# A change to a kernel

A Trainium2 kernel in raw Bass. Each change is traced through the code before it is run; then its result is given, and at the end why.

## The inputs

From the reference program:

~~~python
kernel_name = 'mk_macaron_d1_jaxref_r8_3975e0'
_drawn_inputs = setup_inputs
def setup_inputs(seed: int=0):
    np.random.seed(seed)
    _w = jnp.asarray
    def _L0_attn_setup():
        import jax, jax.numpy as jnp
        import numpy as np
        HEADS = 16
        KV_HEADS = 4
        DIM_HEAD = 128
        DIM = 256
        ROPE_BASE = 10000.0
        def rotate_half(t):
            t1, t2 = jnp.split(t, 2, axis=-1)
            return jnp.concatenate((-t2, t1), axis=-1)
        def apply_rotary(t, cos, sin):
            return t * cos + rotate_half(t) * sin
        key = jax.random.key(seed)
        ks = jax.random.split(key, 6)
        b, n = (4, 128)
        s = 1.0 / np.sqrt(DIM)
        x = jax.random.normal(ks[0], (b, n, DIM), dtype=jnp.float32)
        Wq = jax.random.normal(ks[1], (DIM, HEADS * DIM_HEAD), dtype=jnp.float32) * s
        Wk = jax.random.normal(ks[2], (DIM, KV_HEADS * DIM_HEAD), dtype=jnp.float32) * s
        Wv = jax.random.normal(ks[3], (DIM, KV_HEADS * DIM_HEAD), dtype=jnp.float32) * s
        Wo = jax.random.normal(ks[4], (HEADS * DIM_HEAD, DIM), dtype=jnp.float32) * s
        head_scale = 1.0 + 0.02 * jax.random.normal(ks[5], (1, HEADS, 1, 1), dtype=jnp.float32)
        return {'x': x, 'Wq': Wq, 'Wk': Wk, 'Wv': Wv, 'Wo': Wo, 'head_scale': head_scale}
    _L0_attn_in = _L0_attn_setup()
    def _L0_ffn_setup():
        import jax, jax.numpy as jnp
        import numpy as np
        D_MODEL = 256
        D_EXPERT = 1024
        EPS = 1e-08
        def ternary_quant(w):
            scale = jnp.mean(jnp.abs(w)) + EPS
            q = jnp.clip(jnp.round(w / scale), -1.0, 1.0) * scale
            return w + jax.lax.stop_gradient(q - w)
        key = jax.random.key(seed)
        k_x, k_up, k_gate, k_down = jax.random.split(key, 4)
        std_in = 1.0 / np.sqrt(D_MODEL)
        std_exp = 1.0 / np.sqrt(D_EXPERT)
        return {'x': jax.random.normal(k_x, (4, 256, D_MODEL), dtype=jnp.float32), 'W_up': jax.random.normal(k_up, (D_EXPERT, D_MODEL), dtype=jnp.float32) * std_in, 'W_gate': jax.random.normal(k_gate, (D_EXPERT, D_MODEL), dtype=jnp.float32) * std_in, 'W_down': jax.random.normal(k_down, (D_MODEL, D_EXPERT), dtype=jnp.float32) * std_exp}
    _L0_ffn_in = _L0_ffn_setup()
    _d = {'L0_attn_x': _L0_attn_in['x'], 'L0_attn_Wq': _L0_attn_in['Wq'], 'L0_attn_Wk': _L0_attn_in['Wk'], 'L0_attn_Wv': _L0_attn_in['Wv'], 'L0_attn_Wo': _L0_attn_in['Wo'], 'L0_attn_head_scale': _L0_attn_in['head_scale'], 'L0_ffn_W_up': _L0_ffn_in['W_up'], 'L0_ffn_W_gate': _L0_ffn_in['W_gate'], 'L0_ffn_W_down': _L0_ffn_in['W_down']}
    _x0 = _d['L0_attn_x']
    _d['L0_attn_x'] = jax.random.normal(jax.random.fold_in(jax.random.key(seed), 1), (16, 256, 256), dtype=_x0.dtype)
    del _x0
    return _d
def setup_inputs(seed=0):
    import zlib
    import numpy as np
    out = dict(_drawn_inputs(seed))
    spreads = {}
    factors = {}
    for name, (base, spread) in spreads.items():
        noise = np.random.default_rng([zlib.crc32(name.encode()), seed]).standard_normal(out[name].shape)
        drawn = base * np.exp(spread * noise) if base else spread * noise
        out[name] = jnp.asarray(drawn.astype(out[name].dtype))
    for name, factor in factors.items():
        out[name] = (out[name] * factor).astype(out[name].dtype)
    return out
~~~

## The kernel

This version passes the check below. Parts that the changes do not touch are left out, as marked.

~~~python
from contextlib import ExitStack
import numpy as np
import concourse.bass as bass
from concourse import mybir
F32 = mybir.dt.float32
F16 = mybir.dt.float16
BF16 = mybir.dt.bfloat16
ALU = mybir.AluOpType
ACT = mybir.ActivationFunctionType
AX = mybir.AxisListType
BATCH, SEQ, D = 16, 256, 256
HEADS, KV, DH = 16, 4, 128
E = 1024
TOK = BATCH * SEQ
P = 128
DC = D // P
FC = E // P
TILE = 512
# ... lines 19 to 25 stand in the diff
WTOP = 1024.0
QS = 2.0 ** -7
VS = 2.0 ** -8
PS = 2.0 ** 12
HSC = 2.0 ** -5
MASKED = -1e36
def program(nc, x, wq, wk, wv, wo, hscale, wu, wg, wd, cos_t, sin_t, out):
    ctx = ExitStack()
    with ctx:
        def sb(name, shape, dt):
            return ctx.enter_context(nc.sbuf_tensor(name, shape, dt))
        def pb(name):
            return ctx.enter_context(nc.psum_tensor(name, [P, 512], F32))
        def sem(name):
            return ctx.enter_context(nc.semaphore(name))
        X = sb("X", [P, TOK // P * D], F32)
        XH = sb("XH", [P, DC, TOK], F16)
        XL = sb("XL", [P, DC, TOK], F16)
        TU = sb("TU", [P, DC, E], F16)
        TG = sb("TG", [P, DC, E], F16)
        TD = sb("TD", [P, FC, D], F16)
        WQH, WQL = (sb(n, [P, DC, HEADS * DH], F16) for n in ("WQH", "WQL"))
        WKH, WKL = (sb(n, [P, DC, KV * DH], F16) for n in ("WKH", "WKL"))
        WVH, WVL = (sb(n, [P, DC, KV * DH], F16) for n in ("WVH", "WVL"))
        WOH, WOL = (sb(n, [P, HEADS, D], F16) for n in ("WOH", "WOL"))
        ARENA = sb("ARENA", [P, 8192], F32)
# ... lines 52 to 61 stand in the diff
            return (a.bitcast(dt) if dt is not F32 else a).rearrange("p (b n) -> p b n", b=b)
        SG, H32 = pieces(0, 1024, F32, 2), pieces(1024, 2048, F32, 2)
        HH, HL = pieces(2048, 3072, F16, 4), pieces(3072, 4096, F16, 4)
        XN = pieces(6144, 7168, F32, 4)
# ... lines 66 to 68 left out
        VH, VL = pieces(5120, 5376, F16, 2), pieces(5376, 5632, F16, 2)
        EX = SCR[:, 5632:7168].rearrange("p (b h n) -> p b h n", b=2, h=2)
# ... lines 71 to 76 left out
        MV = sb("MV", [P, 4, 2], F32)
        VE = sb("VE", [P, 4], F32)
        RSTD = sb("RSTD", [P, 4], F32)
# ... lines 80 to 85 stand in the diff
        FREC = sb("FREC", [P, 4], F32)
        SU16 = sb("SU16", [P, 1], F32)
        CS = sb("CS", [P, 1], F32)
        CY0 = sb("CY0", [P, 1], F32)
        CY = sb("CY", [P, 1], F32)
        PMAX = sb("PMAX", [P, 8], F32)
        AMAX = sb("AMAX", [P, 8], F32)
# ... lines 93 to 95 left out
        AFAC = sb("AFAC", [P, 4], F32)
# ... lines 97 to 100 left out
        NM = sb("NM", [P, 2, 4], F32)
        RS = sb("RS", [P, 2, 4], F32)
        RI = sb("RI", [P, 2, 4], F32)
# ... lines 104 to 116 stand in the diff
        ln_st, ln_mv, ln_ve, ln_rs, ln_xn, ln_t, ln_xh, ln_xl = (
            sem("ln_" + n) for n in ("stats", "meanvar", "vareps", "rstd", "xn", "turned", "xh", "xl"))
        ff = [{n: sem(f"{n}_{l}") for n in ("u_done", "g_done", "silu_done", "h_done", "hh_done", "hl_done",
                                            "down_done", "y_done", "x_done")} for l in range(2)]
        out_done = sem("out_done")
        proj, swap, mul, add, qk_hi, qk_lo, v_hi, v_lo = (
# ... lines 123 to 127 left out
        w_done, x2, a_st, a_mv, a_ve, a_rs, a_xn, a_xh, a_xl = (
            sem("at_" + n) for n in ("wo_done", "x2", "stats", "meanvar", "vareps", "rstd", "xn", "xh", "xl"))
        xv = x.rearrange("b (t p) d -> p (b t) d", p=P)
        ov = out.rearrange("b (t p) d -> p (b t) d", p=P)
        XV = X[:, :].rearrange("p (j d) -> p j d", d=D)
        def wait(eng, s, value):
            if not isinstance(value, int) or value > 0:
                eng.wait_ge(s, value)
        def wait_alone(eng, s, value):
            if not isinstance(value, int):
                value = eng.to_reg(value)
                eng.wait_ge(consts, 4)
# ... lines 140 to 155 stand in the diff
            body(0)
            body(1)
            with eng.Fori(2, BATCH) as b:
                body(b)
            body(BATCH)
        def turned_rows(j):
            return 2 * STEPS + 2 * j
        def for_tiles(eng, body):
            body(0)
            with eng.Fori(1, TILES) as n:
                body(n)
        block = ctx.enter_context(nc.Block())
        @block.sync
        def _(sp):
            sp.dma_start(RU, wu.rearrange("(c p) e -> p c e", p=P)).then_inc(ffn_raw[0], 16)
# ... lines 171 to 181 stand in the diff
            sp.wait_ge(out_done, 16 * TILES)
        @block.gpsimd
        def _(gp):
            gp.memset(NEGHALF[:, :], -0.5).then_inc(neghalf, 1)
            gp.memset(IDF[:, :], 0.0).then_inc(consts, 1)
            gp.memset(MASK[:, :], 0.0).then_inc(consts, 1)
            gp.wait_ge(consts, 2)
            gp.affine_select(out=IDF[:, :], in_=IDF[:, :], compare_op=ALU.not_equal, fill=1.0, base=0,
# ... lines 190 to 198 stand in the diff
                gp.tensor_scalar(VE[:, :], MV[:, :, 1], 1.0 / LNS ** 2, EPS / LNS ** 2, ALU.mult, ALU.add).then_inc(ln_ve, 1)
                gp.wait_ge(ln_ve, q + 1)
                gp.tensor_tensor(RSTD[:, :], VE[:, :], NEGHALF[:, :], ALU.pow).then_inc(ln_rs, 1)
            def ffn(layer, n, jobs):
                s = ff[layer]
# ... lines 204 to 211 stand in the diff
                wait(gp, qk_lo, r - 1)
                gp.wait_ge(mul, r + 1)
                gp.tensor_tensor(QK[:, m, :], M1[:, m, :], M2[:, m, :], ALU.add).then_inc(add, 1)
            def rope_lo(r, m, hi, lo):
                gp.wait_ge(qk_hi, r + 1)
# ... lines 217 to 229 left out
            def batch(b):
                for i in range(PAIRS):
                    g, k = divmod(i, 4)
                    u, t = 2 * b + g, PAIRS * b + i
                    r, m = 5 * u + 1 + k, (5 * g + 1 + k) % 2
# ... lines 235 to 240 stand in the diff
                    if real(b, i, 0):
                        if k == 0:
                            rope_lo(r - 1, 1 - m, KH[:, g, :], KL[:, g, :])
# ... lines 244 to 271 stand in the diff
                    j = FC * n + f
                    act.wait_ge(s["u_done"], j + 1)
                    wait(act, s["h_done"], j - 1)
                    act.activation(SG[:, f % 2, :], UB[f % 2][:, :], ACT.Silu, scale=SU16[:, 0:1]).then_inc(s["silu_done"], 1)
# ... lines 276 to 284 stand in the diff
                        for c in range(DC):
# ... lines 286 to 311 stand in the diff
                wait(act, add, r - 1)
                for d, s in ((0, 64), (64, 0)):
                    last = act.copy(M2[d:d + 64, m, :], bk[s:s + 64, :])
                last.then_inc(swap, 1)
            def batch(b):
                for i in range(PAIRS):
                    g, k = divmod(i, 4)
                    u, t = 2 * b + g, PAIRS * b + i
                    if real(b, i, 0):
# ... lines 321 to 328 stand in the diff
                        wait(act, pt_t, 2 * e - 2)
                        for hh in range(2):
                            act.wait_ge(mx, 2 * e + hh + 1)
                            for blk, (lo, hi) in enumerate(BLOCKS):
# ... lines 333 to 336 left out
                    if real(b, i, 4):
# ... lines 338 to 340 left out
                        act.mul(OH[:, h:h + 2 * SEQ], OB[:, :], 1.0 / PS).then_inc(oh, 1)
                    if k == 3 and real(b, i, 0):
# ... lines 343 to 350 stand in the diff
                            e = t - 3
                            act.wait_ge(pt_t, 2 * e + hh + 1)
                            wait(act, o_done, e - 1)
                            act.copy(PH[:, (i - 3) % 2, hh, :], TB[hh][:, 0:384]).then_inc(p_hi, 1)
                        elif rows:
# ... lines 356 to 358 left out
                    if real(b, i, 0):
                        if k == 0:
                            act.wait_ge(add, r)
                            wait(act, s_done, 8 * u - 8)
                            act.copy(KH[:, g, :], QK[:, 1 - m, :]).then_inc(qk_hi, 1)
# ... lines 364 to 393 stand in the diff
                        last = pe.matmul(GB[f % 2][:, :], TG[:, c, f * P:(f + 1) * P], xs[:, c, cols],
                                         start=a + c == 0, stop=a + c == 2)
                last.then_inc(s["g_done"], 1)
            def down(layer, n, f):
                s = ff[layer]
                j = FC * n + f
# ... lines 400 to 407 stand in the diff
                                         TD[:, f, :], start=f == 0 and a == 0 and sub % 2 == 0,
                                         stop=f == FC - 1 and a == 1, skip_group_check=True)
                last.then_inc(s["down_done"], 1)
            def ffn(layer, n, jobs, prev):
                for f in range(FC):
                    up(layer, n, f)
                    if f >= 2:
# ... lines 415 to 438 stand in the diff
                    last = pe.matmul(dst, l(c), r(c), start=start and x == 0, stop=stop and x == len(todo) - 1,
                                     skip_group_check=True)
                return last
            def project_qk(dst, wh, wl, h0, b):
                cols = bass.ds(b * SEQ, SEQ)
# ... lines 444 to 498 left out
            def output(b, i):
                pe.wait_ge(ol, PAIRS * (b - 1) + i + 1)
                if i == 0:
                    wait(pe, x2, 2 * (b - 1))
                for h in (2 * i, 2 * i + 1):
                    for j in range(2):
                        rows = slice(h * SEQ + j * P, h * SEQ + (j + 1) * P)
                        last = pairs(WB[:, j * 256:(j + 1) * 256], lambda c: OH[:, rows], lambda c: OL[:, rows],
                                     lambda c: WOH[:, h, :], lambda c: WOL[:, h, :], 1, h == 0 and j == 0, h == HEADS - 1 and j == 1)
                if i == PAIRS - 1:
                    last.then_inc(w_done, 1)
            def batch(b):
                for i in range(PAIRS):
                    g, k = divmod(i, 4)
                    u, t = 2 * b + g, PAIRS * b + i
                    unit = lambda lag: 2 * b + (i - lag) // 4
# ... lines 515 to 528 stand in the diff
                        project_v(PJ[1], b, g)
                    if real(b, i, 3):
# ... lines 531 to 545 stand in the diff
        def _(ve):
            def stats(q, tile):
                for s in range(SUB):
                    ve.bn_stats(ST[:, s, :], X[:, bass.ds(tile * (SUB * D) + s * D, D)]).then_inc(ln_st, 1)
# ... lines 550 to 566 stand in the diff
                for sub in range(SUB):
                    rows = X[:, bass.ds(tile * (SUB * D) + sub * D, D)]
                    ve.scalar_tensor_tensor(rows, YB[sub // 2][:, (sub % 2) * D:(sub % 2 + 1) * D], CY[:, 0:1], rows,
# ... lines 570 to 576 stand in the diff
                    ve.wait_ge(s["g_done"], j + 1)
# ... lines 578 to 620 stand in the diff
                ve.wait_ge(a_sc_dve, 1)
                ve.tensor_tensor(AMG[:, 1:3], AM4[:, 1:3], AM4[:, 1:3], ALU.max)
                ve.tensor_tensor(AMG[:, 0:1], AM4[:, 0:1], AMAX[:, 4:5], ALU.max)
                ve.tensor_tensor(AMG[:, 3:4], AM4[:, 3:4], AMAX[:, 5:6], ALU.max).then_inc(a_sc_dve, 1)
                ve.wait_ge(a_sc_dve, 2)
                ve.reciprocal(AREC[:, :], AMG[:, :])
                ve.tensor_tensor(SCQ0[:, :], AMG[:, 0:1], AMG[:, 1:2], ALU.mult)
                ve.tensor_tensor(CW0[:, :], AMG[:, 2:3], AMG[:, 3:4], ALU.mult).then_inc(a_sc_dve, 1)
                ve.wait_ge(a_sc_dve, 3)
# ... lines 630 to 671 stand in the diff
                ve.wait_ge(swap, r + 1)
                two = lambda a: a.rearrange("p (h n) -> p h n", h=2)
                for dst, src, tb in ((M1[:, m, :], bk[:, :], COS), (M2[:, m, :], M2[:, m, :], SIN)):
                    last = ve.tensor_tensor(two(dst), two(src), tb[:, :].unsqueeze(1).to_broadcast([P, 2, SEQ]), ALU.mult)
                last.then_inc(mul, 1)
            def batch(b):
                for i in range(PAIRS):
# ... lines 679 to 681 left out
                    if i == 0 and ends(b) is not None:
# ... lines 683 to 688 stand in the diff
                            wait_alone(ve, s_done, 2 * e + hh + 1)
                            for blk, (lo, hi) in enumerate(BLOCKS):
                                c = 2 * hh + blk
                                last = ve.tensor_tensor_reduce(SBK[hh][:, lo:hi], SBK[hh][:, lo:hi], MASK[:, 256 - (hi - lo):256],
                                                               SCQ[:, 0:1], 3e38, ALU.add, ALU.min, NM[:, par, c:c + 1])
# ... lines 694 to 708 stand in the diff
                        ve.scalar_tensor_tensor(OL[:, h:h + 2 * SEQ], OB[:, :], 1.0 / PS, OH[:, h:h + 2 * SEQ],
                                                ALU.mult, ALU.subtract).then_inc(ol, 1)
# ... lines 711 to 716 left out
                    for hh in range(2):
                        if i in (2, 3) and ends(b) is not None:
                            ve.wait_ge(a_xh, 4 * ends(b) + 2 * (i - 2) + hh + 1)
                        if real(b, i, 3):
                            ve.wait_ge(p_hi, 2 * (t - 3) + hh + 1)
                            par = (i - 3) % 2
                            ve.tensor_tensor(PL[:, par, hh, :], TB[hh][:, 0:384], PH[:, par, hh, :], ALU.subtract).then_inc(p_lo, 1)
                        if i in (2, 3) and ends(b) is not None:
# ... lines 725 to 730 stand in the diff
                    rows = X[:, bass.ds(e * (2 * D) + j * D, D)]
                    ve.scalar_tensor_tensor(rows, WB[:, j * 256:(j + 1) * 256], CW[:, 0:1], rows, ALU.mult, ALU.add).then_inc(x2, 1)
            def rows_stats(e):
                for j in range(2):
                    wait_alone(ve, x2, 2 * e + j + 1)
# ... lines 736 to 748 left out
            def last_rows(f):
                if f == 1:
                    rows_center(BATCH - 1)
                if f in (3, 5):
                    for c in range(DC):
                        rows_lo(BATCH - 1, (f - 3) // 2, c)
# ... lines 755 to 763 stand in the diff
    ang = (np.arange(SEQ, dtype=np.float32)[None, :] * inv[:, None]).astype(np.float32)
# ... lines 765 to 786 left out
~~~

## The check

Each version is built for the chip and then run in the instruction-level simulator with its race detector on. The run must end, and the outputs must be finite and agree with the reference within bounds. A version can fail by a data race, a semaphore race, a deadlock, NaN or inf, wrong values, a read of memory that it has not written, or a refusal by the build. The simulator fills memory that was never written with NaN and refuses most reads of bytes that still belong to an earlier tile. The race detector takes semaphore waits and drains, with what follows from them, as order. Queue order serves between TensorE's matmuls and transposes, except in the row-tile case below; on another engine it does not order a compute instruction's write after an earlier compute instruction's read, whatever the distance. It also counts as data races, when nothing orders them, two engines on one PSUM bank and 32-partition quadrant, reads included; two matmuls from different row tiles of one tiling mode into one bank and quadrant; and two Pool instructions in which different Q7 cores both read or both write the same 16 partitions, the cores being counted from each operand's start partition. A wait on an engine's compute instruction covers its earlier compute instructions. Most reads of SBUF or PSUM bytes last written under another tensor's name are refused, padding included.

## Change 1, to the kernel above

~~~diff
--- before.py
+++ after.py
@@ -19,7 +19,6 @@
 TILES = TOK // TILE
 SUB = TILE // P
 PAIRS = HEADS // 2
-UNITS = 2 * BATCH
 STEPS = BATCH * PAIRS
 EPS = 1e-5
 LNS = 16.0
@@ -52,10 +51,11 @@
         RQ, RO = ARENA[:, 0:4096], ARENA[:, 4096:8192]
         OH = ARENA[:, 0:2048].bitcast(F16)
         OL = ARENA[:, 2048:4096].bitcast(F16)
+        XN7 = ARENA[:, 4096:5120].rearrange("p (b n) -> p b n", b=4)
         IDF = sb("IDF", [P, P], F32)
         MASK = sb("MASK", [P, 2 * P], F32)
         SCR = sb("SCR", [P, 9216], F32)
-        RU, RG, RD = (SCR[:, i * 2048:(i + 1) * 2048] for i in range(3))
+        RU, RG, RD = X[:, 4096:6144], X[:, 6144:8192], SCR[:, 4096:6144]
         RK, RV = SCR[:, 7168:8192], SCR[:, 8192:9216]
         def pieces(lo, hi, dt, b):
             a = SCR[:, lo:hi]
@@ -80,6 +80,7 @@
         NEGHALF = sb("NEGHALF", [P, 4], F32)
         HS = sb("HS", [P, HEADS], F32)
         PSUMS = sb("PSUMS", [P, 4], F32)
+        FTOT = sb("FTOT", [P, 4], F32)
         FSC = sb("FSC", [P, 4], F32)
         FHALF = sb("FHALF", [P, 4], F32)
         FNEG = sb("FNEG", [P, 4], F32)
@@ -104,13 +105,14 @@
         bank = [pb(f"bank{i}") for i in range(8)]
         UB, GB, YB, TB = bank[0:2], bank[2:4], bank[4:6], bank[6:8]
         PJ, SBK, OB, WB = bank[0:2], bank[2:4], bank[4], bank[5]
-        xin = [sem(f"x_in{i}") for i in range(3)]
+        xin = [sem(f"x_in{i}") for i in range(4)]
         ffn_raw = [sem(f"ffn_raw{i}") for i in range(3)]
         attn_raw, hs_in, tab_in = sem("attn_raw"), sem("hs_in"), sem("tab_in")
         consts = sem("consts_ready")
         neghalf = sem("neghalf_ready")
-        f_part_act = sem("f_partial_gate")
-        f_part, f_tot, f_sc, tern_a, tern = (sem(n) for n in ("f_partial", "f_total", "f_scales", "tern_cmp", "ternary_ready"))
+        f_part = [sem(f"f_partial{i}") for i in range(3)]
+        tern = [sem(f"ternary_ready{i}") for i in range(3)]
+        f_tot, f_sc, tern_a = (sem(n) for n in ("f_total", "f_scales", "tern_cmp"))
         a_sc_dve = sem("a_scale_steps")
         hs_mul, a_part, a_tot, a_sc = sem("wo_head_scaled"), sem("a_partial"), sem("a_total"), sem("a_scales")
         w_hi, w_ready = sem("w_hi"), sem("attn_weights_ready")
@@ -140,16 +142,19 @@
             eng.wait_ge(s, value)
         BLOCKS = ((0, 128), (128, 384))
         flat = lambda a: a[:, :, :].rearrange("p c n -> p (c n)")
-        CUTS = [(RK, WKH, WKL, 0, 1), (RV, WVH, WVL, 0, 2)] + [(RQ, WQH, WQL, o, 0) for o in range(0, 4096, 1024)]
-        CUTS += [(RO, WOH, WOL, o, 3) for o in range(0, 4096, 1024)]
+        CUTS = [(RQ, WQH, WQL, 1024, 0), (RK, WKH, WKL, 256, 1), (RV, WVH, WVL, 256, 2), (RO, WOH, WOL, 1024, 3)]
+        CUT0 = 3
+        TERNARY = {-1: [(0, 0), (1, 0)], 0: [(0, 1), (1, 1)], 1: [(2, 0), (0, 2)], 2: [(1, 2), (2, 1)], 3: [(0, 3)],
+                   4: [(1, 3)], 5: [(2, 2)], 6: [(2, 3)]}
+        TERN_ORDER = [q for f in TERNARY for q in TERNARY[f]]
         def real(b, i, lag):
             return not isinstance(b, int) or 0 <= PAIRS * b + i - lag < STEPS
         def ln_jobs(n):
             if isinstance(n, int) and n == 0:
-                return (1, 1), None
+                return [(3, 1, 1)]
             if isinstance(n, int) and n == TILES - 1:
-                return None, (2 * n, n - 1)
-            return (2 * n, n + 1), (2 * n + 1, n - 1)
+                return [(4, 2 * n, n - 1)]
+            return [(0, 2 * n, n + 1), (4, 2 * n + 1, n - 1)]
         def ends(b):
             return None if isinstance(b, int) and not 0 <= b - 2 < BATCH else b - 2
         def batches(eng, body):
@@ -171,11 +176,14 @@
             sp.dma_start(RG, wg.rearrange("(c p) e -> p c e", p=P)).then_inc(ffn_raw[1], 16)
             sp.dma_start(RD, wd.rearrange("(c p) d -> p c d", p=P)).then_inc(ffn_raw[2], 16)
             sp.dma_start(XV[:, 4:8, :], xv[:, 4:8, :]).then_inc(xin[1], 16)
-            sp.dma_start(RO, wo.rearrange("(h p) d -> p h d", p=P)).then_inc(attn_raw, 16)
+            sp.dma_start(XV[:, 8:12, :], xv[:, 8:12, :]).then_inc(xin[2], 16)
             sp.dma_start(RK, wk.rearrange("(c p) e -> p c e", p=P)).then_inc(attn_raw, 16)
             sp.dma_start(RV, wv.rearrange("(c p) e -> p c e", p=P)).then_inc(attn_raw, 16)
             sp.dma_start(RQ, wq.rearrange("(c p) e -> p c e", p=P)).then_inc(attn_raw, 16)
-            sp.dma_start(XV[:, 8:32, :], xv[:, 8:32, :]).then_inc(xin[2], 16)
+            sp.dma_start(RO, wo.rearrange("(h p) d -> p h d", p=P)).then_inc(attn_raw, 16)
+            sp.wait_ge(tern[0], 4)
+            sp.wait_ge(tern[1], 4)
+            sp.dma_start(XV[:, 12:32, :], xv[:, 12:32, :]).then_inc(xin[3], 16)
             with sp.Fori(0, TILES) as n:
                 sp.wait_ge(ff[1]["x_done"], n * SUB + SUB)
                 sp.dma_start(ov[:, bass.ds(n * SUB, SUB), :], XV[:, bass.ds(n * SUB, SUB), :]).then_inc(out_done, 16)
@@ -190,9 +198,6 @@
                              pattern=[[-1, P]], channel_multiplier=1).then_inc(consts, 1)
             gp.affine_select(out=MASK[:, P:2 * P], in_=MASK[:, P:2 * P], compare_op=ALU.is_ge, fill=MASKED, base=0,
                              pattern=[[-1, P]], channel_multiplier=1).then_inc(consts, 1)
-            gp.wait_ge(f_part, 2)
-            gp.wait_ge(f_part_act, 1)
-            gp.partition_all_reduce(FSC[:, 0:3], PSUMS[:, 0:3], P, bass.bass_isa.ReduceOp.add).then_inc(f_tot, 1)
             def rstd(q):
                 wait(gp, ln_xn, 4 * q)
                 wait_alone(gp, ln_mv, 4 * q + 4)
@@ -204,8 +209,12 @@
                 for f in range(FC):
                     gp.wait_ge(s["hh_done"], FC * n + f + 1)
                     gp.tensor_tensor(HL[:, f % 4, :], H32[:, f % 2, :], HH[:, f % 4, :], ALU.subtract).then_inc(s["hl_done"], 1)
-                    if f in (0, 4) and jobs[f // 4]:
-                        rstd(jobs[f // 4][0])
+                    for f0, q, _ in jobs:
+                        if f == f0:
+                            rstd(q)
+                    if layer == 0 and isinstance(n, int) and (n, f) == (2, 3):
+                        gp.wait_ge(a_part, 6)
+                        gp.partition_all_reduce(AMAX[:, 0:6], PMAX[:, 0:6], P, bass.bass_isa.ReduceOp.max).then_inc(a_tot, 1)
                     if layer == 1 and isinstance(n, int) and n == 0 and f == 0:
                         rows_rstd(BATCH - 1)
             def rope_add(r, m):
@@ -235,6 +244,8 @@
                     if real(b, i, 0):
                         if k == 0:
                             rope_add(r - 1, 1 - m)
+                        if isinstance(b, int) and b + i == 0:
+                            gp.wait_ge(ff[0]["down_done"], FC * TILES)
                         rope_add(r, m)
                     if real(b, i, 2):
                         norm(t - 2, i % 2)
@@ -244,28 +255,30 @@
                         rope_lo(r, m, QH[:, i % 2, :], QL[:, i % 2, :])
                     if i == 0 and ends(b) is not None:
                         rows_rstd(ends(b))
+                    if isinstance(b, int) and (b, i) == (0, 2):
+                        rstd(2 * TILES - 1)
             gp.wait_ge(neghalf, 1)
             rstd(0)
-            ffn(0, 0, ln_jobs(0))
-            gp.wait_ge(a_part, 6)
-            gp.partition_all_reduce(AMAX[:, 0:6], PMAX[:, 0:6], P, bass.bass_isa.ReduceOp.max).then_inc(a_tot, 1)
-            ffn(0, 1, ln_jobs(1))
-            with gp.Fori(2, TILES - 1) as n:
+            for i in range(3):
+                gp.wait_ge(f_part[i], 1)
+                gp.partition_all_reduce(FTOT[:, i:i + 1], PSUMS[:, i:i + 1], P, bass.bass_isa.ReduceOp.add).then_inc(f_tot, 1)
+            for n in range(CUT0):
+                ffn(0, n, ln_jobs(n))
+            with gp.Fori(CUT0, TILES - 1) as n:
                 ffn(0, n, ln_jobs(n))
             ffn(0, TILES - 1, ln_jobs(TILES - 1))
-            rstd(2 * TILES - 1)
             batches(gp, batch)
-            for_tiles(gp, lambda n: ffn(1, n, (None, None)))
+            for_tiles(gp, lambda n: ffn(1, n, []))
         @block.scalar
         def _(act):
             act.dma_start(XV[:, 0:4, :], xv[:, 0:4, :]).then_inc(xin[0], 16)
             act.dma_start(HS[:, :], hscale).then_inc(hs_in, 16)
             act.dma_start(COS[:, :], cos_t).then_inc(tab_in, 16)
             act.dma_start(SIN[:, :], sin_t).then_inc(tab_in, 16)
-            def ln_hi(q, tile):
+            def ln_hi(q, tile, banks=TB):
                 for c in range(DC):
                     act.wait_ge(ln_t, 2 * q + c + 1)
-                    act.copy(XH[:, c, bass.ds(tile * TILE, TILE)], TB[c][:, :]).then_inc(ln_xh, 1)
+                    act.copy(XH[:, c, bass.ds(tile * TILE, TILE)], banks[c][:, :]).then_inc(ln_xh, 1)
             def ffn(layer, n, jobs):
                 s = ff[layer]
                 for f in range(FC):
@@ -276,9 +289,10 @@
                     act.wait_ge(s["h_done"], j + 1)
                     wait(act, s["down_done"], j - 3)
                     act.copy(HH[:, f % 4, :], H32[:, f % 2, :]).then_inc(s["hh_done"], 1)
-                    if f in (3, 6) and jobs[f // 6]:
-                        ln_hi(*jobs[f // 6])
-                    if layer == 0 and isinstance(n, int):
+                    for f0, q, tile in jobs:
+                        if f == f0 + 2:
+                            ln_hi(q, tile)
+                    if layer == 0:
                         weights(n, f)
                     if layer == 1 and isinstance(n, int) and n == 0 and f in (3, 5):
                         j = (f - 3) // 2
@@ -286,26 +300,28 @@
                             act.wait_ge(pt_t, turned_rows(1 + j) + c + 1)
                             rows_hi(BATCH - 1, j, c)
             def weights(n, f):
-                if n == 0 and f < 4:
+                if isinstance(n, int) and n == 1:
                     if f == 0:
                         act.wait_ge(hs_in, 16)
                         act.wait_ge(attn_raw, 64)
-                    for h in range(4 * f, 4 * f + 4):
+                    for h in range(2 * f, 2 * f + 2):
                         act.mul(RO[:, h * D:(h + 1) * D], RO[:, h * D:(h + 1) * D], HS[:, h:h + 1]).then_inc(hs_mul, 1)
-                cut = f - 1 if n == 1 else f + 6 if n == TILES - 1 else -1
-                if (0 <= cut < 6 and n == 1) or (6 <= cut < 10):
+                if not isinstance(n, int) and f in (1, 3, 4, 5):
                     act.wait_ge(a_sc, 1)
-                    raw, hi, _, o, c = CUTS[cut]
-                    act.mul(flat(hi)[:, o:o + 1024], raw[:, o:o + 1024], AFAC[:, c:c + 1]).then_inc(w_hi, 1)
+                    raw, hi, _, size, c = CUTS[(1, 3, 4, 5).index(f)]
+                    cols = bass.ds((n - CUT0) * size, size)
+                    act.mul(flat(hi)[:, cols], raw[:, cols], AFAC[:, c:c + 1]).then_inc(w_hi, 1)
             def rows_hi(e, j, c):
                 act.copy(XH[:, c, bass.ds(e * SEQ + j * P, P)], TB[c][:, 384:512]).then_inc(a_xh, 1)
             act.wait_ge(ffn_raw[1], 16)
-            act.activation(flat(TG), RG, ACT.Abs, accum_out=PSUMS[:, 1:2]).then_inc(f_part_act, 1)
+            act.activation(flat(TG), RG, ACT.Abs, accum_out=PSUMS[:, 1:2]).then_inc(f_part[1], 1)
             ln_hi(0, 0)
-            act.wait_ge(f_sc, 3)
-            ffn(0, 0, ln_jobs(0))
-            ffn(0, 1, ln_jobs(1))
-            with act.Fori(2, TILES - 1) as n:
+            act.wait_ge(ffn_raw[2], 16)
+            act.activation(flat(TD), RD, ACT.Abs, accum_out=PSUMS[:, 2:3]).then_inc(f_part[2], 1)
+            act.wait_ge(f_sc, 1)
+            for n in range(CUT0):
+                ffn(0, n, ln_jobs(n))
+            with act.Fori(CUT0, TILES - 1) as n:
                 ffn(0, n, ln_jobs(n))
             ffn(0, TILES - 1, ln_jobs(TILES - 1))
             def rope_swap(r, m, bk):
@@ -321,8 +337,12 @@
                         r, m = 5 * u + 1 + k, (5 * g + 1 + k) % 2
                         if k == 0:
                             act.wait_ge(proj, 6 * u + 1)
+                            if isinstance(b, int) and b + i == 0:
+                                act.wait_ge(ff[0]["hl_done"], FC * TILES - 1)
                             rope_swap(r - 1, 1 - m, PJ[0])
                         act.wait_ge(proj, 6 * u + 2 + k)
+                        if isinstance(b, int) and b + i == 0:
+                            act.wait_ge(ff[0]["hl_done"], FC * TILES)
                         rope_swap(r, m, PJ[(k + 1) % 2])
                     if real(b, i, 2):
                         e, par = t - 2, i % 2
@@ -343,8 +363,6 @@
                         act.wait_ge(proj, 6 * u + 6)
                         wait(act, o_done, 4 * u)
                         act.mul(VH[:, :, :].rearrange("p j n -> p (j n)"), PJ[1][:, :], VS).then_inc(v_hi, 1)
-                    if isinstance(b, int) and b + i == 0:
-                        ln_hi(2 * TILES - 1, TILES - 1)
                     rows = i in (2, 3) and ends(b) is not None
                     for hh in range(2):
                         if real(b, i, 3):
@@ -364,30 +382,37 @@
                         act.wait_ge(add, r + 1)
                         wait(act, s_done, 2 * t - 2)
                         act.copy(QH[:, i % 2, :], QK[:, m, :]).then_inc(qk_hi, 1)
+                    if isinstance(b, int) and (b, i) == (0, 3):
+                        ln_hi(2 * TILES - 1, TILES - 1, YB)
             batches(act, batch)
-            for_tiles(act, lambda n: ffn(1, n, (None, None)))
+            for_tiles(act, lambda n: ffn(1, n, []))
         @block.tensor
         def _(pe):
-            def turn(q):
+            def turn(q, rows=XN, banks=TB):
                 wait(pe, ln_xl, 2 * q)
                 for s in range(SUB):
                     pe.wait_ge(ln_xn, 4 * q + s + 1)
-                    if s == SUB - 1:
-                        break
                 for c in range(DC):
                     for s in range(SUB):
-                        last = pe.transpose(TB[c][:, s * P:(s + 1) * P], XN[:, s, c * P:(c + 1) * P], IDF[:, :])
+                        last = pe.transpose(banks[c][:, s * P:(s + 1) * P], rows[:, s, c * P:(c + 1) * P], IDF[:, :])
                     last.then_inc(ln_t, 1)
             def up(layer, n, f):
                 s = ff[layer]
                 j = FC * n + f
                 cols = bass.ds(n * TILE, TILE)
+                making = layer == 0 and isinstance(n, int) and n == 0 and f % 2 == 0
+                if making:
+                    pe.wait_ge(tern[0], f // 2 + 1)
                 wait(pe, s["silu_done"], j - 1)
                 for a, xs in enumerate((XH, XL)):
+                    if making and f == 0:
+                        pe.wait_ge((ln_xh, ln_xl)[a], 2)
                     for c in range(DC):
                         last = pe.matmul(UB[f % 2][:, :], TU[:, c, f * P:(f + 1) * P], xs[:, c, cols],
                                          start=a + c == 0, stop=a + c == 2)
                 last.then_inc(s["u_done"], 1)
+                if making:
+                    pe.wait_ge(tern[1], f // 2 + 1)
                 wait(pe, s["h_done"], j - 1)
                 for a, xs in enumerate((XH, XL)):
                     for c in range(DC):
@@ -400,8 +425,11 @@
                 pe.wait_ge(s["hl_done"], j + 1)
                 if f == 0:
                     wait(pe, s["x_done"], SUB * n)
-                if f == 0 and isinstance(n, int) and n == 0:
-                    pe.wait_ge(*((tern, 3), (x2, UNITS))[layer])
+                if isinstance(n, int) and n == 0:
+                    if layer == 0 and f % 2 == 0:
+                        pe.wait_ge(tern[2], f // 2 + 1)
+                    if layer == 1 and f == 0:
+                        pe.wait_ge(x2, 2 * BATCH)
                 for sub in range(SUB):
                     for a, hs in enumerate((HH, HL)):
                         last = pe.matmul(YB[sub // 2][:, (sub % 2) * D:(sub % 2 + 1) * D], hs[:, f % 4, sub * P:(sub + 1) * P],
@@ -415,24 +443,22 @@
                         down(layer, n, f - 2)
                     elif prev:
                         down(layer, n - 1, f + FC - 2)
-                    if f in (2, 6) and jobs[f // 6]:
-                        turn(jobs[f // 6][0])
+                    for f0, q, _ in jobs:
+                        if f == f0 + 2:
+                            turn(q)
                     if layer == 1 and isinstance(n, int) and n == 0 and f in (2, 4):
                         turn_rows(BATCH - 1, (f - 2) // 2)
             pe.wait_ge(consts, 4)
             turn(0)
-            pe.wait_ge(tern, 2)
-            pe.wait_ge(ln_xl, 2)
             ffn(0, 0, ln_jobs(0), False)
-            pe.wait_ge(ln_xl, 4)
-            ffn(0, 1, ln_jobs(1), True)
-            with pe.Fori(2, TILES - 1) as n:
+            for n in range(1, CUT0):
+                pe.wait_ge(ln_xl, 4 * n if n == 1 else 4 * n - 2)
+                ffn(0, n, ln_jobs(n), True)
+            with pe.Fori(CUT0, TILES - 1) as n:
                 pe.wait_ge(ln_xl, 4 * n - 2)
                 ffn(0, n, ln_jobs(n), True)
             pe.wait_ge(ln_xl, 4 * TILES - 6)
             ffn(0, TILES - 1, ln_jobs(TILES - 1), True)
-            down(0, TILES - 1, FC - 2)
-            down(0, TILES - 1, FC - 1)
             def pairs(dst, lh, ll, rh, rl, n, start, stop):
                 todo = [(l, r, c) for l, r in ((lh, rh), (lh, rl), (ll, rh)) for c in range(n)]
                 for x, (l, r, c) in enumerate(todo):
@@ -515,14 +541,27 @@
                     if real(b, i, 0):
                         if k == 0:
                             wait(pe, mul, 5 * u)
+                            if isinstance(b, int) and b + i == 0:
+                                pe.wait_ge(ff[0]["silu_done"], FC * TILES - 1)
                             project_qk(PJ[0], WKH, WKL, 2 * g, b)
+                            if isinstance(b, int) and b + i == 0:
+                                down(0, TILES - 1, FC - 2)
                             wait(pe, v_lo, u)
                         else:
                             pe.wait_ge(mul, 5 * u + k)
+                        if isinstance(b, int) and b + i == 0:
+                            pe.wait_ge(ff[0]["silu_done"], FC * TILES)
                         project_qk(PJ[(k + 1) % 2], WQH, WQL, 8 * g + 2 * k, b)
+                        if isinstance(b, int) and b + i == 0:
+                            down(0, TILES - 1, FC - 1)
                     if real(b, i, 2):
                         scores(t - 2, (i - 2) % PAIRS, unit(2))
+                    if isinstance(b, int) and b == BATCH and i in (2, 3):
+                        output(b, 2 * i - 2)
+                        output(b, 2 * i - 1)
                     if real(b, i, 4):
+                        if isinstance(b, int) and (b, i) == (0, 4):
+                            pe.wait_ge(ln_xl, 4 * TILES)
                         values(t - 4, (i - 4) % PAIRS, unit(4))
                     if real(b, i, 0) and k == 3:
                         pe.wait_ge(mul, 5 * u + 4)
@@ -531,15 +570,15 @@
                         turn_probs(t - 3, (i - 3) % PAIRS, ends(b), i - 2)
                     elif i == 3 and ends(b) is not None:
                         turn_rows(ends(b), 1)
-                    if isinstance(b, int) and b + i == 0:
-                        turn(2 * TILES - 1)
-                    if not isinstance(b, int) or b > 0:
+                    if isinstance(b, int) and (b, i) == (0, 3):
+                        turn(2 * TILES - 1, XN7, YB)
+                    if not isinstance(b, int) or 0 < b < BATCH or b == BATCH and i in (0, 1, 6, 7):
                         output(b, i)
-            pe.wait_ge(w_ready, 10)
+            pe.wait_ge(w_ready, 4 * len(CUTS))
             batches(pe, batch)
-            ffn(1, 0, (None, None), False)
+            ffn(1, 0, [], False)
             with pe.Fori(1, TILES) as n:
-                ffn(1, n, (None, None), True)
+                ffn(1, n, [], True)
             down(1, TILES - 1, FC - 2)
             down(1, TILES - 1, FC - 1)
         @block.vector
@@ -550,17 +589,17 @@
                 for s in range(SUB):
                     wait_alone(ve, ln_st, 4 * q + s + 1)
                     ve.bn_aggr(MV[:, s, :], ST[:, s, :]).then_inc(ln_mv, 1)
-            def center(q, tile):
+            def center(q, tile, rows=XN):
                 ve.wait_ge(ln_rs, q + 1)
                 wait(ve, ln_t, 2 * q)
                 for s in range(SUB):
-                    ve.tensor_scalar(XN[:, s, :], X[:, bass.ds(tile * (SUB * D) + s * D, D)], MV[:, s, 0:1],
+                    ve.tensor_scalar(rows[:, s, :], X[:, bass.ds(tile * (SUB * D) + s * D, D)], MV[:, s, 0:1],
                                      RSTD[:, s:s + 1], ALU.subtract, ALU.mult).then_inc(ln_xn, 1)
-            def ln_lo(q, tile):
+            def ln_lo(q, tile, banks=TB):
                 for c in range(DC):
                     cols = bass.ds(tile * TILE, TILE)
                     ve.wait_ge(ln_xh, 2 * q + c + 1)
-                    ve.tensor_tensor(XL[:, c, cols], TB[c][:, :], XH[:, c, cols], ALU.subtract).then_inc(ln_xl, 1)
+                    ve.tensor_tensor(XL[:, c, cols], banks[c][:, :], XH[:, c, cols], ALU.subtract).then_inc(ln_xl, 1)
             def residual(layer, tile):
                 s = ff[layer]
                 ve.wait_ge(s["down_done"], FC * tile + FC)
@@ -570,7 +609,6 @@
                                             ALU.mult, ALU.add).then_inc(s["x_done"], 1)
             def ffn(layer, n, jobs, prev):
                 s = ff[layer]
-                ahead, behind = jobs
                 for f in range(FC):
                     j = FC * n + f
                     ve.wait_ge(s["silu_done"], j + 1)
@@ -578,43 +616,74 @@
                     wait(ve, s["hl_done"], j - 1)
                     ve.scalar_tensor_tensor(H32[:, f % 2, :], SG[:, f % 2, :], CS[:, 0:1], GB[f % 2][:, :],
                                             ALU.mult, ALU.mult).then_inc(s["h_done"], 1)
-                    if layer == 0 and isinstance(n, int):
+                    if layer == 0:
                         weights(n, f)
                     if layer == 1 and isinstance(n, int) and n == 0:
                         last_rows(f)
-                    if f == 0 and ahead:
-                        stats(*ahead)
+                    for f0, q, tile in jobs:
+                        if f == f0:
+                            if f0 == 4:
+                                wait_alone(ve, s["x_done"], SUB * n)
+                            stats(q, tile)
                     if f == 1 and prev:
                         residual(layer, n - 1)
-                    if f == 1 and ahead:
-                        center(*ahead)
-                    if f == 3 and ahead:
-                        ln_lo(*ahead)
-                    if f == 4 and behind:
-                        wait_alone(ve, s["x_done"], SUB * n)
-                        stats(*behind)
-                    if f == 5 and behind:
-                        center(*behind)
-                    if f == 7 and behind:
-                        ln_lo(*behind)
+                    for f0, q, tile in jobs:
+                        if f == f0 + 1:
+                            center(q, tile)
+                        if f == f0 + 3:
+                            ln_lo(q, tile)
             def weights(n, f):
-                maxima = {2: (RK, 0, 1024, 1), 3: (RV, 0, 1024, 2), 4: (RQ, 0, 2048, 0), 5: (RQ, 2048, 4096, 4),
-                          6: (RO, 0, 2048, 3), 7: (RO, 2048, 4096, 5)}
-                if n == 0 and f in maxima:
-                    raw, a, z, c = maxima[f]
-                    if f == 2:
+                if isinstance(n, int):
+                    if n == 0 and f in TERNARY:
+                        ternary(f)
+                    maxima = {(0, 7): (RK, 0, 1024, 1), (1, 0): (RV, 0, 1024, 2), (1, 2): (RQ, 0, 2048, 0),
+                              (1, 6): (RQ, 2048, 4096, 4), (2, 0): (RO, 0, 2048, 3), (2, 2): (RO, 2048, 4096, 5)}
+                    if (n, f) in maxima:
+                        raw, a, z, c = maxima[n, f]
                         ve.wait_ge(attn_raw, 64)
-                    if f == 6:
-                        ve.wait_ge(hs_mul, HEADS)
-                    ve.tensor_reduce(PMAX[:, c:c + 1], raw[:, a:z], AX.X, ALU.max, apply_absolute_value=True).then_inc(a_part, 1)
-                if n == 1 and f == 0:
-                    scales()
-                cut = f - 2 if n == 1 else f + 5 if n == TILES - 1 else -1
-                if (0 <= cut < 6 and n == 1) or (6 <= cut < 10):
-                    ve.wait_ge(w_hi, cut + 1)
-                    raw, hi, lo, o, c = CUTS[cut]
-                    ve.scalar_tensor_tensor(flat(lo)[:, o:o + 1024], raw[:, o:o + 1024], AFAC[:, c:c + 1],
-                                            flat(hi)[:, o:o + 1024], ALU.mult, ALU.subtract).then_inc(w_ready, 1)
+                        if n == 2:
+                            ve.wait_ge(hs_mul, HEADS)
+                        ve.tensor_reduce(PMAX[:, c:c + 1], raw[:, a:z], AX.X, ALU.max, apply_absolute_value=True).then_inc(a_part, 1)
+                    if (n, f) == (2, 6):
+                        scales()
+                elif f in (2, 4, 5, 6):
+                    i = (2, 4, 5, 6).index(f)
+                    raw, hi, lo, size, c = CUTS[i]
+                    cols = bass.ds((n - CUT0) * size, size)
+                    ve.wait_ge(w_hi, (n - CUT0) * len(CUTS) + i + 1)
+                    ve.scalar_tensor_tensor(flat(lo)[:, cols], raw[:, cols], AFAC[:, c:c + 1],
+                                            flat(hi)[:, cols], ALU.mult, ALU.subtract).then_inc(w_ready, 1)
+            def ternary(f):
+                for i, q in TERNARY[f]:
+                    if q == 0:
+                        ternary_scale(i)
+                    raw, t = ((RU, TU), (RG, TG), (RD, TD))[i]
+                    if i < 2:
+                        raw, t = raw.rearrange("p (c e) -> p c e", c=DC)[:, :, q * 256:(q + 1) * 256], t[:, :, q * 256:(q + 1) * 256]
+                    else:
+                        raw, t = raw[:, q * 512:(q + 1) * 512], flat(t)[:, q * 512:(q + 1) * 512]
+                    ve.tensor_scalar(t, raw, FNEG[:, i:i + 1], None, ALU.is_lt).then_inc(tern_a, 1)
+                    ve.wait_ge(tern_a, TERN_ORDER.index((i, q)) + 1)
+                    ve.scalar_tensor_tensor(t, raw, FHALF[:, i:i + 1], t, ALU.is_gt, ALU.subtract).then_inc(tern[i], 1)
+            def ternary_scale(i):
+                ve.wait_ge(f_tot, i + 1)
+                outs = [(FSC, 1.0), (FHALF, 0.5), (FNEG, -0.5)]
+                if i == 0:
+                    ve.tensor_scalar(SU16[:, :], FTOT[:, 0:1], 1.0 / (D * E) / LNS, 1e-8 / LNS, ALU.mult, ALU.add)
+                for dst, by in outs:
+                    last = ve.tensor_scalar(dst[:, i:i + 1], FTOT[:, i:i + 1], by / (D * E), by * 1e-8, ALU.mult, ALU.add)
+                last.then_inc(f_sc, 1)
+                ve.wait_ge(f_sc, (1, 4, 6)[i])
+                if i == 0:
+                    ve.reciprocal(FREC[:, 0:1], FSC[:, 0:1]).then_inc(f_sc, 1)
+                    ve.wait_ge(f_sc, 2)
+                    ve.tensor_scalar(CS[:, :], FREC[:, 0:1], HSC, None, ALU.mult).then_inc(f_sc, 1)
+                if i == 1:
+                    ve.tensor_tensor(CY0[:, :], FSC[:, 0:1], FSC[:, 1:2], ALU.mult).then_inc(f_sc, 1)
+                    ve.wait_ge(f_sc, 5)
+                if i == 2:
+                    ve.tensor_tensor(CY[:, :], CY0[:, :], FSC[:, 2:3], ALU.mult).then_inc(f_sc, 1)
+                    ve.wait_ge(f_sc, 7)
             def scales():
                 ve.wait_ge(a_tot, 1)
                 ve.tensor_scalar(AM4[:, :], AMAX[:, 0:4], 1e-18, None, ALU.max).then_inc(a_sc_dve, 1)
@@ -630,42 +699,20 @@
                 ve.tensor_scalar(SCQ[:, :], SCQ0[:, :], -DH ** -0.5 / (WTOP * LNS * QS) ** 2, None, ALU.mult)
                 ve.tensor_scalar(CW[:, :], CW0[:, :], 1.0 / (VS * WTOP * LNS * WTOP), None, ALU.mult)
                 ve.tensor_scalar(AFAC[:, :], AREC[:, :], WTOP, None, ALU.mult).then_inc(a_sc, 1)
-            ve.wait_ge(ffn_raw[0], 16)
-            ve.tensor_reduce(PSUMS[:, 0:1], RU, AX.X, ALU.add, apply_absolute_value=True).then_inc(f_part, 1)
             ve.wait_ge(xin[0], 16)
             stats(0, 0)
-            ve.wait_ge(ffn_raw[2], 16)
-            ve.tensor_reduce(PSUMS[:, 2:3], RD, AX.X, ALU.add, apply_absolute_value=True).then_inc(f_part, 1)
+            ve.wait_ge(ffn_raw[0], 16)
+            ve.tensor_reduce(PSUMS[:, 0:1], RU, AX.X, ALU.add, apply_absolute_value=True).then_inc(f_part[0], 1)
             ve.wait_ge(consts, 4)
             center(0, 0)
-            ve.wait_ge(f_tot, 1)
-            ve.tensor_scalar(FSC[:, 0:3], FSC[:, 0:3], 1.0 / (D * E), 1e-8, ALU.mult, ALU.add).then_inc(f_sc, 1)
-            ve.wait_ge(f_sc, 1)
-            ve.tensor_scalar(SU16[:, :], FSC[:, 0:1], 1.0 / LNS, None, ALU.mult)
-            ve.tensor_tensor(CY0[:, :], FSC[:, 0:1], FSC[:, 1:2], ALU.mult)
-            ve.tensor_scalar(FHALF[:, 0:3], FSC[:, 0:3], 0.5, None, ALU.mult)
-            ve.tensor_scalar(FNEG[:, 0:3], FSC[:, 0:3], -0.5, None, ALU.mult)
-            ve.reciprocal(FREC[:, 0:1], FSC[:, 0:1]).then_inc(f_sc, 1)
-            ve.wait_ge(f_sc, 2)
-            ve.tensor_tensor(CY[:, :], CY0[:, :], FSC[:, 2:3], ALU.mult)
-            ve.tensor_scalar(CS[:, :], FREC[:, 0:1], HSC, None, ALU.mult).then_inc(f_sc, 1)
-            for i, (r, t) in enumerate(((RU, TU), (RG, TG), (RD, TD))):
-                ve.wait_ge(ffn_raw[i], 16)
-                if i == 1:
-                    ve.wait_ge(f_part_act, 1)
-                ve.tensor_scalar(flat(t), r, FNEG[:, i:i + 1], None, ALU.is_lt).then_inc(tern_a, 1)
-                ve.wait_ge(tern_a, i + 1)
-                ve.scalar_tensor_tensor(flat(t), r, FHALF[:, i:i + 1], flat(t), ALU.is_gt, ALU.subtract).then_inc(tern, 1)
-                if i == 0:
-                    ln_lo(0, 0)
-            ve.wait_ge(xin[1], 16)
-            ffn(0, 0, ln_jobs(0), False)
-            ve.wait_ge(xin[2], 16)
-            ffn(0, 1, ln_jobs(1), True)
-            with ve.Fori(2, TILES - 1) as n:
+            ternary(-1)
+            ln_lo(0, 0)
+            for n in range(CUT0):
+                ve.wait_ge(xin[n + 1], 16)
+                ffn(0, n, ln_jobs(n), n > 0)
+            with ve.Fori(CUT0, TILES - 1) as n:
                 ffn(0, n, ln_jobs(n), True)
             ffn(0, TILES - 1, ln_jobs(TILES - 1), True)
-            residual(0, TILES - 1)
             ve.wait_ge(tab_in, 32)
             def rope_mul(r, m, bk):
                 wait(ve, add, r - 1)
@@ -683,6 +730,8 @@
                         rows_residual(ends(b))
                     if k == 0 and real(b, i, 0):
                         rope_mul(r - 1, 1 - m, PJ[0])
+                    if isinstance(b, int) and (b, i) == (0, 4):
+                        ln_lo(2 * TILES - 1, TILES - 1, YB)
                     if real(b, i, 2):
                         e, par = t - 2, i % 2
                         for hh in range(2):
@@ -694,15 +743,15 @@
                             last.then_inc(mx, 1)
                     if real(b, i, 0):
                         rope_mul(r, m, PJ[(k + 1) % 2])
-                    if isinstance(b, int) and b + i == 0:
-                        ve.wait_ge(ff[0]["x_done"], SUB * TILES)
-                        stats(2 * TILES - 1, TILES - 1)
-                        center(2 * TILES - 1, TILES - 1)
-                        ln_lo(2 * TILES - 1, TILES - 1)
+                    if isinstance(b, int) and (b, i) == (0, 1):
+                        residual(0, TILES - 1)
                     if real(b, i, 2):
                         ve.wait_ge(ex, 2 * e + 2)
                         wait(ve, pn, 2 * e - 2)
                         ve.reciprocal(RI[:, par, :], RS[:, par, :]).then_inc(rcp, 1)
+                    if isinstance(b, int) and (b, i) == (0, 2):
+                        ve.wait_ge(ff[0]["x_done"], SUB * TILES)
+                        stats(2 * TILES - 1, TILES - 1)
                     if real(b, i, 4):
                         ve.wait_ge(oh, t - 3)
                         h = 2 * ((i - 4) % PAIRS) * SEQ
@@ -725,6 +774,8 @@
                             rows_lo(ends(b), i - 2, hh)
                     if i == 0 and ends(b) is not None:
                         rows_stats(ends(b))
+                    if isinstance(b, int) and (b, i) == (0, 3):
+                        center(2 * TILES - 1, TILES - 1, XN7)
             def rows_residual(e):
                 ve.wait_ge(w_done, e + 1)
                 for j in range(2):
@@ -755,9 +806,9 @@
             batches(ve, batch)
             rows_residual(BATCH - 1)
             rows_stats(BATCH - 1)
-            ffn(1, 0, (None, None), False)
+            ffn(1, 0, [], False)
             with ve.Fori(1, TILES) as n:
-                ffn(1, n, (None, None), True)
+                ffn(1, n, [], True)
             residual(1, TILES - 1)
 def rotary_tables():
     inv = (1.0 / np.float32(10000.0) ** (np.arange(0, DH, 2, dtype=np.float32) / np.float32(DH))).astype(np.float32)
~~~

### Trace

1. Hunks in order.
 - `UNITS` goes; `XN7` is placed in `ARENA[4096:5120]`; `RU`, `RG` move into `X[4096:8192]`, `RD` stays in `SCR[4096:6144]`; `FTOT` is added.
 - `xin` grows to 4; `f_part` and `tern` become lists; `CUTS` and `ln_jobs` are rewritten, `TERNARY` is new.
 - SP: the x load is split, its last part behind `tern[0]`, `tern[1]`.
 - Pool: three all-reduces into `FTOT`; max-reduce at (2,3); `down_done` gate; `rstd(15)` at (0,2).
 - ACT: Abs over `RD`, head scaling in n=1, cuts in the Fori, `hl_done` gates, `ln_hi(15)` at (0,3).
 - PE: quarter waits, last two `down` calls inside batch 0, `turn(15)` into `YB`, outputs regrouped in batch 16.
 - DVE: ternary quarters, rescheduled maxima and scales, late residual and LayerNorm.

2. Does the last x load overwrite live weights? Rows 12:32 are columns 3072:8192, covering `RU` and `RG`. SP waits for 4 on each of `tern[0]` and `tern[1]`. Those DVE increments follow the last reads of each raw block. ACT's Abs read of `RG` precedes `f_part[1]`, then `f_tot` 2, which DVE waited for. The earlier x loads end at column 3072. Ordered.

3. Is x present when used? n=0 waits `xin[1]` for tile 1, n=1 `xin[2]` for tile 2, n=2 `xin[3]` for tile 3, whose load needs quarters made in n=0. Tiles 4 to 7 come in the same last load. Closed without a cycle.

4. Is `RD` clear of FFN scratch? `HL` ends at 4096 and `XN` starts at 6144. `RK`, `RV` start at 7168. No overlap during the FFN.

5. Startup: does it cycle? DVE does stats, `f_part[0]`, then center after Pool's `rstd(0)`. PE turns, ACT does `ln_hi(0,0)`, then gives `f_part[2]`. Pool supplies `f_tot` 1, 2, 3. ACT's Abs and `ln_hi` need nothing from ternary. It moves.

6. `f_sc` by hand: i=0 gives 1, 2, 3; i=1 gives 4 then 5; i=2 gives 6 then 7. The waits (1,4,6), 2, 5, 7 match. Is `CS` read stale? No wait for 3 stands, and the Trainium skill's VectorE page warns that DRAIN does not protect a scalar read. But `tern_a` 1 is incremented by a later DVE instruction and is waited for, so `CS` is covered. `SU16` precedes the instruction that gives 1, for which ACT waits. The formulas keep (sum/(D*E)+1e-8) with the same factors.

7. Quarters: `TU` quarter q holds blocks 2q, 2q+1. PE f=0,2,4,6 wait for 1,2,3,4. `tern[0]` reaches these at DVE f=-1,0,1,3; `tern[1]` at -1,0,2,4; each is earlier than its PE block needs. `tern[2]` comes at f=1,2,5,6; `down` 0,2,4 run at PE f=2,4,6 and `down` 6 in n=1 f=0, still with integer n-1=0. ACT's dummy Abs writes into `TG`, `TD` are before `f_tot` 2 and 3. No deadlock and no overlap.

8. LayerNorm jobs: q0 tile 0, q1 tile 1, then n=1 has q2 tile 2 and q3 tile 0, n=6 has q12 tile 7 and q13 tile 5, n=7 has q14 tile 6, leaving q15. PE's `ln_xl` gates: n=1 wants 4, n=2 wants 6, n=3 wants 10, n=7 wants 26, exactly q1, q2, q4, q12. Stats at f0, center f0+1, turn and hi f0+2, lo f0+3; residual(n-1) at f=1 stands before the f0=4 stats. For n=0, f0=3 ends at f=6. Counts agree.

9. Maxima: six `a_part` increments at (0,7),(1,0),(1,2),(1,6),(2,0),(2,2); Pool waits for 6 at (2,3); `scales` at (2,6). Head scaling gives 8*2=16 increments in n=1, and DVE waits for 16 before each RO maximum. Closed.

10. Cuts: Fori trips n=3,4,5,6. Sizes 4*1024=4096 and 4*256=1024 cover the flat weights. `w_hi` waits run 1..4 at n=3, 13..16 at n=6. ACT f=1,3,4,5 precedes DVE f=2,4,5,6. `w_ready` ends at 16, PE's wait. DVE reads `AFAC` after `w_hi`, which follows ACT's `a_sc` wait.

11. Does early attention touch live FFN banks? `PJ[0]` is `UB[0]`, gated by `silu_done` 63; `PJ[1]` by 64. `SBK` is `GB`, written at i=2 after `mul` waits, which follow h of block 63. `TB` at i=3 likewise follows DVE's q14 `ln_lo`, before rope on DVE. `down` 62 and 63 write `YB`; residual at (0,1) waits for 64.

12. SBUF aliases in that overlap: the placement of the rope buffers is in lines left out, so it is not judged. The gates `hl_done` 63 and 64 on ACT and `down_done` 64 on Pool bound the last readers of `H32` and `HH`/`HL`; DVE writes `M1` after `swap`.

13. q15 chain: DVE stats (0,2) after `x_done` 32; Pool `rstd` (0,2) after its norm, whose `rcp` precedes the stats; DVE center at the end of (0,3). Its `p_hi` waits need `turn_probs`, which PE issues before `turn(15)`. ACT `ln_hi` then DVE `ln_lo` in (0,4). PE's `ln_xl` 32 wait precedes `values` into `OB`=`YB[0]`. Is `turn` colliding with residual's read of `YB`? It waits for `ln_xn` 64, after residual on DVE. No cycle, no collision.

14. `XN7` against `RO`: the RO reads end before `w_ready` 16, reaching DVE through PE's `proj` and `swap`. `EX` overlaps old `XN`, last read by `turn(14)`, which ACT waited for via `ln_t`. Ordered.

15. Batch 16 outputs: steps 0,1 give 0,1; step 2 gives 2,3; step 3 gives 4,5; steps 6,7 give 6,7. Output 5 needs `ol` 126, made at DVE step 1. Each pair occurs once, and the last gives `w_done` 16. `2 * BATCH` equals the old 32.

16. Every suspicion closes. The riskiest new access is `turn(15)` into `YB` during attention, closed by `ln_xn` before and `pe.wait_ge(ln_xl, 4 * TILES)` after. The left-out alias lines hold the remaining doubt. The forecast is a pass.

Verdict before the run: it passes the check (chance of passing: 82 in 100).

### Result

The version passed the check.

## Why change 1 passed

A near version failed with a data race:

~~~text
PsumBankConflict: PSUM bank conflict (core 0): PE WRITE(bank0) and the earlier Activation READ(bank0) both use PSUM bank 0, partitions 0-31, and nothing orders them: the earlier instruction is Activation instruction #191 and engine PE is only synchronized with Activation instructions through #190.
Prior Instruction I-1097 : ACT Activation wait:S[h_done_0]>=61 out=[dt.float32@SCR_set:[[9216, 128], [1, 512]]] in=[dt.float32@bank0_set:[[512, 128], [1, 512]], 0, dt.float32@SU16_set:[[1, 128], [1, 1]], 0] func=ActivationFunctionType.Silu  update:S[silu_done_0]++1
[cut]
~~~

From that version to this one:

~~~diff
--- before.py
+++ after.py
@@ -542,4 +542,6 @@
                         if k == 0:
                             wait(pe, mul, 5 * u)
+                            if isinstance(b, int) and b + i == 0:
+                                pe.wait_ge(ff[0]["silu_done"], FC * TILES - 1)
                             project_qk(PJ[0], WKH, WKL, 2 * g, b)
                             if isinstance(b, int) and b + i == 0:
~~~

The fragile place is the first attention projection. `PJ = bank[0:2]` shares its banks with `UB`. The change moves `down(0, TILES - 1, FC - 2)` and `down(0, TILES - 1, FC - 1)` behind `project_qk(PJ[0], ...)`.

Bank 0's last FFN reader is the Silu of tile 7, f=6, j=62. It waits for `h_done` 61 and raises `silu_done` to 63. The PE's own FFN waits reach only `silu_done` 62 directly, and `down` for j=61 waits for `hl_done` 62, which covers no more. Before the change, the final `down` calls waited for `hl_done` 63 and 64, which follow that Silu.

`pe.wait_ge(ff[0]["silu_done"], FC * TILES - 1)` waits for 63 and restores the order. The near version lacks only this. Its message names a PE write and an ACT read of bank 0 with `wait:S[h_done_0]>=61`, the PE being synchronized only through #190.

The deciding rule is the checker's, in the message: two engines on one bank and quadrant need an order. The Trainium skill's PSUM page gives the same hazard for the chip. The wait for `FC * TILES` does this for `PJ[1]`; its removal was not run.

The trace in hindsight. The forecast was right. Step 11 decided it: it named `PJ[0]` as `UB[0]`, gated by `silu_done` 63, the very wait the near version lacks, though it did not show that PE's other waits stop at 62. Step 12 left the rope buffers unjudged because their placement is left out, and step 13 relied on Pool's `norm`, whose body is left out. The pass settles both for the simulator, along with the late LayerNorm chain and the regrouped outputs.

To carry over. When work that reuses a PSUM bank is moved ahead of instructions whose waits used to cover the bank's last reader, find that reader and its semaphore value, and check that the writing engine waits for at least that value, directly or through a later semaphore that follows it, before its first new write.
